# A change to a kernel

A Trainium2 kernel in raw Bass. Each change is traced through the code before it is run; then its result is given, and at the end why.

## The inputs

From the reference program:

~~~python
kernel_name = 'mk_hybrid_d2_jaxref_r8_0c78fb'
~~~

The reference program's inputs, by name, type and shape:

~~~text
L0_attn_a_x: float32 [4, 512, 128]
L0_attn_a_Wq: float32 [4, 128, 128]
L0_attn_a_Wk: float32 [4, 128, 128]
L0_attn_a_Wv: float32 [4, 128, 128]
L0_attn_a_Wo: float32 [4, 128, 128]
L0_attn_a_bo: float32 [4, 128]
L0_attn_a_ln1_g: float32 [4, 128]
L0_attn_a_ln1_b: float32 [4, 128]
L0_attn_a_W1: float32 [4, 128, 512]
L0_attn_a_b1: float32 [4, 512]
L0_attn_a_W2: float32 [4, 512, 128]
L0_attn_a_b2: float32 [4, 128]
L0_attn_a_ln2_g: float32 [4, 128]
L0_attn_a_ln2_b: float32 [4, 128]
L0_attn_b_w_attn: float32 [128, 384]
L0_attn_b_w_proj: float32 [128, 128]
L0_attn_b_embk: float32 [128, 8]
L0_attn_b_embv: float32 [128, 8]
L0_ffn_Wg: float32 [128, 8]
L0_ffn_bg: float32 [8]
L0_ffn_We: float32 [8, 128, 128]
L0_ffn_be: float32 [8, 128]
L1_attn_a_Wq: float32 [128, 128]
L1_attn_a_bq: float32 [128]
L1_attn_a_Wk: float32 [128, 128]
L1_attn_a_bk: float32 [128]
L1_attn_a_Wv: float32 [128, 128]
L1_attn_a_bv: float32 [128]
L1_attn_a_Wo: float32 [128, 128]
L1_attn_a_bo: float32 [128]
L1_attn_a_rel_k_emb: float32 [257, 8]
L1_attn_a_rel_v_emb: float32 [257, 8]
L1_attn_b_Wq: float32 [128, 128]
L1_attn_b_bq: float32 [128]
L1_attn_b_Wk: float32 [128, 128]
L1_attn_b_bk: float32 [128]
L1_attn_b_Wv: float32 [128, 128]
L1_attn_b_bv: float32 [128]
L1_attn_b_k_kernel: float32 [128, 256]
L1_attn_b_k_D: float32 [128]
L1_attn_b_ssm_kernel: float32 [128, 256]
L1_attn_b_D: float32 [128]
L1_attn_b_Wo: float32 [128, 128]
L1_attn_b_bo: float32 [128]
L1_ffn_wqkv: float32 [2, 128, 1536]
L1_ffn_q_scale: float32 [2, 64]
L1_ffn_k_scale: float32 [2, 64]
L1_ffn_wo: float32 [2, 512, 128]
L1_ffn_ln_g: float32 [2, 128]
L1_ffn_ln_b: float32 [2, 128]
L1_ffn_w1: float32 [2, 128, 682]
L1_ffn_b1: float32 [2, 682]
L1_ffn_w2: float32 [2, 341, 128]
L1_ffn_b2: float32 [2, 128]
~~~

## The kernel

This version passes the check below. Parts that the changes do not touch are left out, as marked.

~~~python
from contextlib import ExitStack
import concourse.bass as bass
from concourse import mybir
F32 = mybir.dt.float32
F32R = mybir.dt.float32r
ALU = mybir.AluOpType
ACT = mybir.ActivationFunctionType
AX = mybir.AxisListType
P = 128
C = 4
T = 512
NT = T // P
BANKS = 8
NEG = -1.0e30
EPS = 1e-5
DEPTH_A, DH_A, LOC, BUCKET = 4, 16, 4, 64
NB_A = T // BUCKET
HID_A = 4 * P
HEADS_R, D_R, QG = 16, 8, 8
GROUPS = T // QG
TILES = C * GROUPS
CHUNKS = TILES // 4
BATCH = 16
BATCHES = TILES // BATCH
SCORES, TURN, EMBED, CHOSEN = 6, 8, 10, 12
FOLDS, VALUES = ((24, 26), (18, 26)), 24
STEPS = TILES + BATCH + 2
assert STEPS % 2 == 0
ET_W = 2 * T - QG
EV_LO, EV_W = 2 * P, 3 * P
SEG, NEAR_W = 3 * P + QG, 6 * P + QG
EXPERTS = 8
DEPTH_W, HEADS_W, D_W, WIN = 2, 8, 64, 64
PAIRS = HEADS_W // 2
HID_W, HT_W = 341, 3
TAPS, DFT = 256, 384
FT = DFT // P
def columns(parts):
    at, out = 0, {}
    for name, width in parts:
        out[name] = (at, width)
        at += width
    return out, at
CONST, CONST_W = columns([
    ("ident", 128), ("mean", 128), ("ones", 128), ("pair_ones", 128), ("own_query", 128), ("fold", 128),
    ("zeros", 64), ("spread_mask", 16), ("repeat", 192), ("causal_query", 128), ("causal_rows", 248), ("diag_query", 128), ("local_mask", 256),
    ("swap_mask", 64), ("window_mask", 192), ("linear_mask", 64), ("lower", 64), ("eps", 4)])
EXACT_W = sum(CONST[name][1] for name in ("repeat", "causal_query", "causal_rows"))
WORK_W, LOW = 23328, 16168
WA, WA_W = columns([
    ("q_loc", 128), ("k_loc", 128), ("qkv", 256), ("o", 128), ("w1", HID_A), ("w2", HID_A),
    ("bo", 1), ("g1", 1), ("b1n", 1), ("b1", 4), ("b2", 1), ("g2", 1), ("b2n", 1)])
WE, WE_W = columns([("experts", EXPERTS * P), ("gate", EXPERTS), ("be", P), ("bg", EXPERTS)])
WR, WR_W = columns([("q", 128), ("k", 128), ("v", 128), ("o", 128), ("bq", 1), ("bk", 1), ("bv", 1), ("bo", 1)])
WW, WW_W = columns([
    ("q", 512), ("k", 512), ("v", 512), ("o", 512),
    ("w1a", HT_W * P), ("w1g", HT_W * P), ("w2", HT_W * P),
    ("qs", 1), ("ks", 1), ("g", 1), ("b", 1), ("b1a", HT_W), ("b1g", HT_W), ("b2", 1)])
WH, WH_W = columns([("q", 128), ("k", 128), ("v", 128), ("o", 128), ("kernels", 2 * TAPS),
                    ("bq", 1), ("bk", 1), ("bv", 1), ("bo", 1), ("k_D", 1), ("D", 1)])
# ... lines 61 to 72 stand in the diff
        self.src, self.via, self.dst = src, via, dst
        self.gain, self.table, self.name = gain, table, name
        self.u, self.tile = u, tile
STREAM = (("stream_done", 1, 1),)
def each(name, per, n=None):
    return tuple((name, per, i + 1) for i in range(n or per))
LAST_READ = {
    "enter": STREAM,
    "norm_mean": (("norm_centered", 1, 1),),
    "norm_scale": (("norm_rstd", 1, 1),),
    "a_project": (("a_local_copied", LOC + 1, LOC), ("a_local_copied", LOC + 1, LOC + 1)) + each("a_token_copied", 2),
    "a_context": (("a_q_turned", 1, 1), ("a_context_read", 1, 1)),
    "a_scores": each("a_scored", LOC),
    "a_turn": (("a_turned_act", 1, 1), ("a_turned_dve", 1, 1)),
    "a_values": (("a_normalised", 1, 1),),
    "a_out": (("a_heads", 1, 1),) + STREAM,
    "a_mlp": each("a_gelu", 4) + STREAM,
    "gate": (("gate_copied", 1, 1),),
    "gate_turn": each("gate_turned", C),
    "expert": tuple(("expert_scaled", 16, 2 * (4 * e + 3) + a + 1) for a in range(2) for e in range(2)),
    "expert_out": STREAM,
    "r_project": (("r_q_copied", 1, 1), ("r_keys_split", 1, 1), ("r_values_copied", 1, 1)),
    "r_out": STREAM,
    "w_rotate": (("w_sin", 1, 1),),
    "w_length": (("w_inverse", 1, 1),),
    "w_value": (("w_v_copied", 1, 1),),
    "w_scores": (("w_scored", 4, 3), ("w_scored", 4, 4)),
    "w_turn": (("w_turned_act", 1, 1), ("w_turned_dve", 1, 1)),
    "w_values": (("w_heads_copied", 1, 1),),
    "w_out": STREAM,
    "w_mlp": tuple((x, HT_W, j + 1) for j in range(HT_W) for x in ("w_gelu", "w_gated")) + STREAM,
    "h_kernels": (("h_taps", 1, 1),) + each("h_spectra", 4),
    "h_project": each("h_projected", 3),
    "h_turn": (("h_turned", 1, 1),),
    "h_forward": each("h_transformed", 2),
    "h_inverse": (("h_convolved", 1, 1),),
    "h_out": STREAM,
    "leave": (("token_out_done", 1, 1),)}
HELD = (6, 7)
SHORT = (0, 1, 2, 3, 4, 5)
def make_plan():
    plan, seen, released = [], {}, []
    banks, before, newest = [], [], [-1] * BANKS
    state = {"tile": 0, "stream": 0, "load": -1, "pool": range(BANKS)}
    lane_norm, lane_shift, lane_stream = [-1] * C, [-1] * C, [0] * C
    def add(kind, load=None, **more):
        n = seen.get(kind, 0)
        seen[kind] = n + 1
        lane = more.get("c", 0)
        if kind == "norm_mean":
            lane_norm[lane] += 1
        if kind == "shift":
            lane_shift[lane] += 1
# ... lines 126 to 132 stand in the diff
            step.tile = tuple(newest)
        for name, a, b in LAST_READ.get(kind, ()):
            b_ = min(HELD if kind == "w_values" else state["pool"], key=lambda one: (newest[one], one))
            banks.append(b_)
            before.append(newest[b_])
            newest[b_] = len(released)
            released.append((name, state["stream"] + 1 if name == "stream_done" else a * n + b))
        state["tile"] += len(LAST_READ.get(kind, ()))
        if kind in ("enter", "a_out", "a_mlp", "expert_out", "r_out", "w_out", "w_mlp", "h_out", "fold"):
            state["stream"] += 1
            lane_stream[lane] = state["stream"]
        plan.append(step)
        return step
    def weights():
        state["load"] += 1
        add("weights", name=LOADS[state["load"]])
    def norm(**how):
        for c in range(C):
            add("norm_mean", c=c, **how)
        for c in range(C):
            add("norm_scale", c=c, **how)
    def stage_a():
        first = dict(src="inner", via="norm", dst="normed", gain=("g1", "b1n"), table=WA)
        second = dict(src="inner", via="stream", dst="normed", gain=("g2", "b2n"), table=WA)
        weights()
        norm(**first)
        for layer in range(DEPTH_A):
            load = state["load"]
            for i in range(C * NT + 3):
                c, w = divmod(i, NT)
                if i == 0:
                    add("a_project", c=0)
                if i < C * NT:
                    add("a_scores", c=c, w=w, i=i)
                if i == 0:
                    add("a_linear", c=0)
                if w == 3 and c + 1 < C:
                    add("a_linear", c=c + 1)
                if 1 <= i <= C * NT:
                    add("a_turn", c=(i - 1) // NT, w=(i - 1) % NT, i=i - 1)
                if 2 <= i <= C * NT + 1:
                    add("a_values", c=(i - 2) // NT, w=(i - 2) % NT, i=i - 2)
                if w == 1 and c < C:
                    add("a_context", c=c)
                if w == 2 and c + 1 < C:
                    add("a_project", c=c + 1)
                if w == 2 and 1 <= c:
                    add("a_out", c=c - 1)
                if layer and i == 0:
                    add("norm_scale", c=2, **first)
                    add("norm_mean", c=3, **first)
                if layer and i == 1:
                    add("norm_scale", c=3, **first)
                if w == 3 and 1 <= c:
                    add("norm_mean", c=c - 1, **second)
                if w == 0 and 2 <= c:
                    add("norm_scale", c=c - 2, **second)
            add("norm_mean", c=3, **second)
            add("a_mlp", c=0)
            add("norm_scale", c=3, **second)
            add("a_mlp", c=1)
            if layer < DEPTH_A - 1:
                weights()
                if layer == 0:
                    add("tables", which=0)
                first["via"] = "stream"
                add("norm_mean", c=0, **first)
                add("a_mlp", c=2, load=load)
                add("norm_scale", c=0, **first)
                add("norm_mean", c=1, **first)
                add("a_mlp", c=3, load=load)
                add("norm_scale", c=1, **first)
                add("norm_mean", c=2, **first)
            else:
                add("a_mlp", c=2)
                add("a_mlp", c=3)
        for c in range(C):
            add("fold", c=c)
    def stage_e():
        weights()
        norm(src="outer", via="stream", dst="normed", gain=None, table=None)
        add("gate")
        if seen["gate"] == 2:
            add("tables", which=1)
        for c in range(C):
            for half in range(2):
                add("expert", c=c, half=half)
                if c == 0 and half == 0:
                    add("gate_turn")
            add("expert_out", c=c)
    def stage_r(which):
        weights()
        norm(src="outer", via="stream", dst="normed", gain=None, table=None)
        for c in range(C):
            add("r_project", c=c, which=which)
        add("core", which=which)
        for c in range(C):
            add("r_out", c=c, which=which)
    def stage_w():
        of_shifted = dict(src="shifted", via="shift", dst="normed", gain=("g", "b"), table=WW)
        weights()
        if seen.get("shift", 0) == 0:
            add("tables", which=2)
        for c in range(C):
            add("shift", c=c, via="norm")
        for layer in range(DEPTH_W):
            load = state["load"]
            state["pool"] = SHORT
            items = [(c, x, pt) for c in range(C) for pt in range(PAIRS) for x in ("q", "k")]
            slot, newest_in = [], {}
            for r, (c, x, pt) in enumerate(items):
                slot.append(next(one for one in ((c - 1) % C, c) if not slot or one != slot[-1]))
            def rotate(r):
                c, x, pt = items[r]
                add("w_rotate", c=c, x=x, pt=pt, which=slot[r])
            def length(r):
                c, x, pt = items[r]
                add("w_length", c=c, x=x, pt=pt, which=slot[r], i=r - newest_in.get(slot[r], r - C))
                newest_in[slot[r]] = r
            def scale(r):
                c, x, pt = items[r]
                add("w_scale", c=c, x=x, pt=pt, which=slot[r])
            def added(r):
                c, x, pt = items[r]
                add("w_add", c=c, x=x, pt=pt, which=slot[r])
            lane_items, lane_pairs = 2 * PAIRS, PAIRS * NT // 2
            for j in range(lane_items + 3):
                if j >= 3:
                    scale(j - 3)
                if j < lane_items:
                    rotate(j)
                    added(j)
                if 1 <= j <= lane_items:
                    length(j - 1)
                if j == lane_items:
                    for a in range(NT):
                        add("w_value", c=0, i=a)
            pairs = [(c, i, hp) for c in range(C) for hp in range(PAIRS) for i in range(0, NT, 2)]
            first, held = seen.get("w_scores", 0), None
# ... lines 272 to 280 stand in the diff
                    lane, i, hp = pairs[j]
                    add("w_scores", c=lane, i=i, hp=hp)
                if r < C * lane_items:
                    rotate(r)
                if j < len(pairs):
                    add("w_exps", c=lane, i=i, hp=hp)
                if 1 <= j <= len(pairs):
                    lane, i, hp = pairs[j - 1]
                    add("w_turn", c=lane, i=i, hp=hp)
                if r < C * lane_items:
# ... lines 291 to 296 stand in the diff
                    lane, i, hp = pairs[j - 2]
                    if i == 0:
                        held = add("w_values", c=lane, i=i, hp=hp, u=first + j - 2)
                    else:
                        add("w_values_on", c=lane, i=i, hp=hp, u=first + j - 2, tile=held)
                        add("w_heads", c=lane, hp=hp, tile=held)
                if c and at == 2:
                    add("w_out", c=c - 1)
                if 0 < c < C and at == 2:
                    add("shift", c=c - 1, via="stream")
                if 0 < c < C and at == 4:
                    add("norm_mean", c=c - 1, **of_shifted)
                if 0 < c < C and at == 6:
                    add("norm_scale", c=c - 1, **of_shifted)
            state["pool"] = range(BANKS)
            add("shift", c=3, via="stream")
            add("w_mlp", c=0)
            add("norm_mean", c=3, **of_shifted)
            add("w_mlp", c=1)
            add("norm_scale", c=3, **of_shifted)
            if layer < DEPTH_W - 1:
                weights()
                add("shift", c=0, via="stream")
                add("w_mlp", c=2, load=load)
                add("shift", c=1, via="stream")
                add("w_mlp", c=3, load=load)
                add("shift", c=2, via="stream")
                add("shift", c=3, via="stream")
            else:
                add("w_mlp", c=2)
                add("w_mlp", c=3)
        for c in range(C):
            add("fold", c=c)
    def stage_h():
        weights()
        add("h_kernels")
        norm(src="outer", via="stream", dst="normed", gain=None, table=None)
        for c in range(C):
            add("h_project", c=c)
        for conv in range(2):
            for c in range(C):
                add("h_turn", c=c, conv=conv)
                add("h_forward", c=c, conv=conv)
                if c:
                    add("h_inverse", c=c - 1, conv=conv)
            add("h_inverse", c=C - 1, conv=conv)
        for c in range(C):
            add("h_out", c=c)
    for c in range(C):
        add("enter", c=c)
    norm(src="outer", via="stream", dst="inner", gain=None, table=None)
    stage_a()
    stage_e()
    stage_r(0)
    stage_e()
    stage_r(1)
    norm(src="outer", via="stream", dst="inner", gain=None, table=None)
    stage_w()
    stage_h()
    norm(src="outer", via="stream", dst="inner", gain=None, table=None)
    stage_w()
    for c in range(C):
        add("leave", c=c)
    return plan, released, banks, before
class Tile:
    def __init__(self, which, G):
        self.which, self.G, self.g = which, G, G % BATCH
        self.at = which * TILES + G
        self.batch = G // BATCH
        self.lane, self.block = divmod(self.batch, NT)
        self.group = BATCH * self.block + self.g
        self.nk = NT if which else self.block + 1
        self.slot = G // QG % 3
        self.cols = slice(QG * (G % QG), QG * (G % QG + 1))
def halves_of(batch):
    first, second = 2 * batch % 3, (2 * batch + 1) % 3
    return (0, 64) if first < second else (64, 0)
def hybrid_network(nc, ins, scratch, out):
    plan, released, bank_of, tile_before = make_plan()
    ctx = ExitStack()
    with ctx:
# ... lines 378 to 462 left out
        at = WR_W + 2048 + T
# ... lines 464 to 497 left out
        def wt(step, table_, name, lo=0, width=None):
            a, w = table_[name]
            s = slots[step.load % 2]
# ... lines 501 to 511 left out
        def source_ready(eng, s, c):
            if s.via == "shift":
                eng.wait_ge(sem("shift_done"), C * s.shift + c + 1)
            elif s.via == "norm":
                eng.wait_ge(sem("norm_done"), C * (s.norm - (s.kind == "norm_mean")) + c + 1)
            else:
                eng.wait_ge(sem("stream_done"), s.updated[c])
        def reached(eng, name, count):
            if not isinstance(count, int) or count > 0:
                eng.wait_ge(sem(name), count)
# ... lines 522 to 534 left out
        def weights_here(eng, s):
            eng.wait_ge(sem(f"slot{s.load % 2}_loaded"), 16 * (s.load // 2 + 1))
        @block.sync
        def _(sp):
            stage_ends = {}
            for s in plan:
                if s.load >= 0 and s.kind not in ("weights", "tables"):
                    stage_ends[s.load] = s.stream + (s.kind in ("fold", "a_mlp", "expert_out", "r_out", "w_mlp", "h_out"))
            def tables(s):
                if s.which < 2:
# ... lines 545 to 575 left out
                    for j in range(2 * QG):
                        shift = QG - 1 - j % QG
                        sp.dma_start(key_table[D_R * j:D_R * j + D_R, 0:wide], ET8[0:D_R, shift:shift + wide])\
# ... lines 579 to 595 left out
            def weights(s):
                if s.load >= 2:
                    sp.wait_ge(sem("stream_done"), stage_ends[s.load - 2])
                src = ins["w" + s.name]
                sp.dma_start(slots[s.load % 2][:, 0:src.shape[1]], src).then_inc(sem(f"slot{s.load % 2}_loaded"), 16)
# ... lines 601 to 614 left out
            order = [s for s in plan if s.kind == "enter"] + [s for s in plan if s.kind == "weights"][:2]
            loads = {s.load: s for s in plan if s.kind == "weights"}
            for s in plan:
                if s.kind == "w_rotate" and s.load + 1 in loads and loads[s.load + 1] not in order:
                    order.append(loads[s.load + 1])
                if s.kind in ("weights", "tables", "leave", "w_rotate") and s not in order:
                    order.append(s)
            for s in order:
                {"tables": tables, "weights": weights, "enter": enter, "leave": leave, "w_rotate": w_rotate}[s.kind](s)
            sp.wait_ge(sem("out_written"), 16 * C)
        @block.tensor
        def _(pe):
# ... lines 627 to 639 left out
            def leave(s):
                pe.wait_ge(sem("stream_done"), s.stream - C + s.c + 1)
# ... lines 642 to 651 left out
            def a_project(s):
                pe.wait_ge(sem("norm_done"), C * s.norm + s.c + 1)
# ... lines 654 to 722 left out
            def a_mlp(s):
                pe.wait_ge(sem("norm_done"), C * s.norm + s.c + 1)
# ... lines 725 to 731 left out
            def gate(s):
                o = take(s.k)
                for c in range(C):
                    pe.wait_ge(sem("norm_done"), C * s.norm + c + 1)
# ... lines 736 to 760 left out
            def r_project(s):
                pe.wait_ge(sem("norm_done"), C * s.norm + s.c + 1)
# ... lines 763 to 769 left out
            def core(s):
# ... lines 771 to 782 left out
                def spread(t):
                    if t.g % 4 == 0:
                        Q = t.at // 4
                        pe.wait_ge(sem("r_spread"), 2 * Q + 2)
                        if s.which:
                            pe.wait_ge(sem("r_keys_spread"), 2 * (Q - CHUNKS) + 2)
                            reached(pe, "r_position_copied", 4 * folds_before(1, t.G + SCORES - 2))
# ... lines 790 to 804 left out
                def scores(t):
                    Q, o = t.at // 4, bank[t.G % 2]
                    reached(pe, "r_exp", t.at - 1)
                    mine = slice((t.g % 4) * P, (t.g % 4 + 1) * P)
                    for half, keys_ in ((0, KR_HI), (0, KR_LO), (1, KR_HI)):
                        mm(o[:, 0:t.nk * P], A4[:, half, Q % 2, mine], keys_[:, t.lane, 0:t.nk * P],
# ... lines 811 to 820 left out
                def turn(t):
                    pe.wait_ge(sem("r_normal"), t.at + 1)
                    reached(pe, "r_turn_copied", t.at - 1)
# ... lines 824 to 827 left out
                def embedded(t):
                    pe.wait_ge(sem("r_turn_copied"), t.at + 1)
                    reached(pe, "r_chosen", t.at - 1)
# ... lines 831 to 846 left out
                def values(T_):
# ... lines 848 to 850 left out
                    lane, block = divmod(k, NT)
# ... lines 852 to 855 left out
                    if part == 0:
                        pe.wait_ge(sem("r_values_spread"), 4 * (C * s.which + lane) + 4)
                        reached(pe, "r_head_copied", BATCHES * s.which + k)
# ... lines 859 to 864 left out
                def fold(T_):
                    for half, lag in enumerate(FOLDS[s.which]):
# ... lines 867 to 877 left out
                        else:
                            pe.wait_ge(sem("r_diagonal"), min(CHUNKS * 2, CHUNKS + (T_ - 4) // 4 + 1))
                            reached(pe, "r_position_copied", 4 * folds_before(s.which, T_))
# ... lines 881 to 902 left out
            def w_rotate(s):
                pe.wait_ge(sem("shift_done"), C * s.shift + s.c + 1)
# ... lines 905 to 910 left out
            def w_scores(s):
                pe.wait_ge(sem("w_scaled"), 8 * (s.n // 8) + 2 * s.hp + 2)
                banks = [take(s.k + a) for a in range(2)]
                for u in range(2):
                    i = s.i + u
                    lo = 0 if i else WIN
                    for a in range(2):
                        rows_ = slice(D_W * a, D_W * a + D_W)
                        last = mm(banks[a][:, 256 * u + WIN + lo:256 * u + 256], QW[rows_, s.hp, i * P:(i + 1) * P],
                                  KW[rows_, s.hp, i * P - WIN + lo:(i + 1) * P])
                        if u:
                            last.then_inc(tile_full, 1)
            def w_turn(s):
                pe.wait_ge(sem("w_weighed"), s.n + 1)
# ... lines 925 to 931 left out
            def head_values(s, o):
                pe.wait_ge(sem("w_turned_act"), s.u + 1)
                pe.wait_ge(sem("w_turned_dve"), s.u + 1)
                for u in range(2):
                    i = s.i + u
                    for blk in range(0 if i else 1, 2):
                        for a in range(2):
                            h = 2 * s.hp + a
# ... lines 940 to 943 left out
            def w_values(s):
                if s.hp == 0:
# ... lines 946 to 955 left out
            def w_mlp(s):
                pe.wait_ge(sem("norm_done"), C * s.norm + s.c + 1)
# ... lines 958 to 981 left out
            def h_project(s):
                pe.wait_ge(sem("norm_done"), C * s.norm + s.c + 1)
                for j, x in enumerate("kvq"):
                    mm(take(s.k + j)[:, :], wt(s, WH, x), normed[:, s.c, :]).then_inc(tile_full, 1)
            def h_turn(s):
                if s.conv == 0:
# ... lines 988 to 1021 left out
            for s in plan:
                if s.kind in parts:
                    parts[s.kind](s)
        @block.scalar
        def _(act):
# ... lines 1027 to 1109 left out
            def w_rotate(s):
                if s.c == 0 and s.pt == 0 and s.x == "q":
                    act.wait_ge(sem("norm_done"), C * (s.norm + 1))
                full(s.k)
                act.activation(SQW[:, s.which, :], tile_of(s.k)[:, :], ACT.Square).then_inc(sem("w_squared"), 1)
            def w_length(s):
# ... lines 1116 to 1119 left out
                reached(act, "w_scaled", s.n - s.i + 1)
# ... lines 1121 to 1139 left out
            def w_heads(s):
                act.wait_ge(sem("w_valued"), s.n + 1)
                copy(AW[:, s.hp, :], tile_of(s.tile.k)[:, :]).then_inc(sem("w_heads_copied"), 1)
# ... lines 1143 to 1168 left out
            for s in plan:
                if s.kind in parts:
                    parts[s.kind](s)
        @block.vector
        def _(dve):
# ... lines 1174 to 1215 left out
            def add_residual(s, k, stream, bias=None):
                o = full(k)[:, :]
                if bias is None:
                    step = dve.tensor_tensor(stream[:, s.c, :], o, stream[:, s.c, :], ALU.add)
                else:
                    step = dve.scalar_tensor_tensor(out=stream[:, s.c, :], in0=o, scalar=bias, in1=stream[:, s.c, :],
                                                    op0=ALU.add, op1=ALU.add)
                step.then_inc(sem("stream_done"), 1)
            def fold(s):
                dve.wait_ge(sem("stream_done"), s.stream)
# ... lines 1226 to 1364 left out
            def core(s):
# ... lines 1366 to 1371 left out
                def chosen(t):
                    half = t.G // QG % 2
                    dve.wait_ge(sem("r_embedded"), t.at + 1)
                    if t.G % QG == 0:
                        reached(dve, "r_folded", 2 * BATCHES * s.which + 2 * (t.batch - 1) + half + 1 if t.batch else 0)
# ... lines 1377 to 1391 left out
                def position_copy(T_):
                    for half, lag in enumerate(FOLDS[s.which]):
# ... lines 1394 to 1397 left out
                        lane, block = divmod(k, NT)
                        to = block * P + 64 * half
                        rows_ = slice(32 * lane, 32 * lane + 32)
# ... lines 1401 to 1409 left out
                def head_copy(T_):
# ... lines 1411 to 1416 left out
                    lane, block = divmod(k, NT)
                    places = [(0, 0, P)] if halves_of(k)[0] == 0 else [(0, 64, 64), (64, 0, 64)]
                    for to, src, n in places:
                        dst, o = centered[:, lane, block * P + to:block * P + to + n], bank[7][:, src:src + n]
# ... lines 1421 to 1438 left out
                add_residual(s, s.k, outer, wt(s, WR, "bo") if s.which else None)
            def w_rotate(s):
                t = 0 if s.x == "q" else 2
                if s.n == 0:
                    dve.wait_ge(sem("rotary_loaded"), 16)
                reached(dve, "w_scaled", s.n - 2)
                dve.wait_ge(sem("w_squared"), s.n + 1)
                dve.scalar_tensor_tensor(out=R1[:, s.n % 3, :], in0=full(s.k)[:, :], scalar=wt(s, WW, s.x + "s"),
                                         in1=rotary[:, t, :], op0=ALU.mult, op1=ALU.mult).then_inc(sem("w_cos"), 1)
                dve.scalar_tensor_tensor(out=RS[:, s.n % 3, :], in0=full(s.k)[:, :], scalar=wt(s, WW, s.x + "s"),
                                         in1=rotary[:, t + 1, :], op0=ALU.mult, op1=ALU.mult).then_inc(sem("w_sin"), 1)
            def w_scale(s):
                dve.wait_ge(sem("w_added"), s.n + 1)
                dve.wait_ge(sem("w_inverse"), s.n + 1)
                dve.scalar_tensor_tensor(out=(QW if s.x == "q" else KW)[:, s.pt, :], in0=RNW[:, s.which, :], scalar=1e12,
                                         in1=R1[:, s.n % 3, :], op0=ALU.min, op1=ALU.mult).then_inc(sem("w_scaled"), 1)
            def w_scores(s):
                small = small_w[:, s.n % 4]
                banks = [full(s.k + a) for a in range(2)]
                for u in range(2):
                    lo = 64 if s.i + u else P
                    for a in range(2):
                        one = 2 * u + a
                        dve.tensor_tensor_reduce(out=PW[:, s.n % 3, one, lo:256], in0=banks[a][:, 256 * u + lo:256 * u + 256],
                                                 in1=k_("window_mask")[:, lo - 64:192], scale=-8.0, scalar=3e38,
                                                 op0=ALU.add, op1=ALU.min, accum_out=small[:, one:one + 1])\
                            .then_inc(sem("w_scored"), 1)
            def w_turn(s):
                o = full(s.k + 1)
                dve.tensor_copy(TW[:, s.n % 2, 1], o[:, :]).then_inc(sem("w_turned_dve"), 1)
            def w_weigh(s):
                dve.wait_ge(sem("w_exp"), s.n + 1)
                dve.reciprocal(small_w[:, s.n % 4, 8:12], small_w[:, s.n % 4, 4:8]).then_inc(sem("w_inverted"), 1)
            def w_out(s):
                add_residual(s, s.k, inner)
            def w_mlp(s):
                for j in range(HT_W):
                    o = full(s.k + 2 * j + 1)[:, :]
                    dve.wait_ge(sem("w_gelu"), HT_W * s.n + j + 1)
                    dve.scalar_tensor_tensor(out=HW[:, s.n % 2, j, :], in0=o, scalar=wt(s, WW, "b1a", j, 1),
                                             in1=GW[:, s.n % 2, j, :], op0=ALU.add, op1=ALU.mult).then_inc(sem("w_gated"), 1)
                add_residual(s, s.k + 2 * HT_W, inner, wt(s, WW, "b2"))
            def h_forward(s):
                dve.wait_ge(sem("h_spectra"), 4)
                dve.wait_ge(sem("h_transformed"), 2 * (s.n + 1))
                for part, m in ((0, M1), (1, M2)):
                    last = dve.tensor_tensor(m[:, s.n % 2], bc(XH[:, s.n % 2, part, :].unsqueeze(1), [P, 2, DFT]),
                                             SPEC[:, s.conv], ALU.mult)
                last.then_inc(sem("h_multiplied"), 1)
            def h_inverse(s):
                k = KH[:, s.c, :]
                dve.scalar_tensor_tensor(out=k, in0=k, scalar=wt(s, WH, "D" if s.conv else "k_D"), in1=full(s.k)[:, :],
                                         op0=ALU.mult, op1=ALU.add).then_inc(sem("h_convolved"), 1)
                dve.wait_ge(sem("h_convolved"), s.n + 1)
                if s.conv == 0:
                    dve.tensor_tensor(k, k, VH[:, s.c, :], ALU.mult).then_inc(sem("h_kv"), 1)
                else:
                    dve.tensor_tensor(VH[:, s.c, :], k, QH[:, s.c, :], ALU.mult).then_inc(sem("h_gated"), 1)
            def h_out(s):
                add_residual(s, s.k, outer, wt(s, WH, "bo"))
            parts = dict(weights=lambda s: weights_here(dve, s), tables=tables, enter=enter, leave=leave, norm_mean=norm_mean, norm_scale=norm_scale, fold=fold, a_project=a_project,
                         a_linear=a_linear, a_context=a_context, a_scores=a_scores, a_turn=a_turn, a_values=a_values,
                         a_out=a_out, a_mlp=a_mlp, gate=gate, expert=expert, expert_out=expert_out, r_project=r_project,
                         core=core, r_out=r_out, w_rotate=w_rotate, w_scale=w_scale, w_scores=w_scores, w_turn=w_turn,
                         w_weigh=w_weigh, w_out=w_out, w_mlp=w_mlp, h_forward=h_forward, h_inverse=h_inverse, h_out=h_out)
            dve.wait_ge(sem("const_loaded"), 16)
            for s in plan:
                if s.kind in parts:
                    parts[s.kind](s)
        @block.gpsimd
        def _(pool):
            half = P // 2
            def norm_scale(s):
                if s.gain:
                    if s.affine == 0:
                        pool.memset(QL, 0.0).then_inc(sem("a_q_cleared"), 1)
                        pool.wait_ge(sem("a_q_cleared"), 1)
                    pool.wait_ge(sem("norm_scaled"), s.affine + 1)
                    a = streams[s.dst][:, s.c, :]
                    pool.tensor_scalar(a, a, wt(s, s.table, s.gain[1]), None, ALU.add).then_inc(sem("norm_done"), 1)
# ... lines 1519 to 1524 stand in the diff
                    pool.wait_ge(sem("first_cleared"), 1)
                if s.c == 0 and s.via == "norm":
                    for lane in range(C):
                        source_ready(pool, s, lane)
                    stage = s.n // (2 * DEPTH_W * C)
                    pool.memset(PW.rearrange("p a b t -> p (a b) t")[:, :, 0:P], 0.0).then_inc(sem("pad_cleared"), 1)
                    pool.wait_ge(sem("pad_cleared"), stage + 1)
                pool.tensor_copy(shifted[0:half, s.c, :], inner[0:half, s.c, :])
                pool.tensor_copy(shifted[half:P, s.c, 1:T], inner[half:P, s.c, 0:T - 1]).then_inc(sem("shift_done"), 1)
                pool.wait_ge(sem("shift_done"), s.n + 1)
            def gate(s):
                if s.n == 0:
                    pool.wait_ge(sem("value_table"), 32)
                    rows_ = value_table.rearrange("p (x d) -> p x d", d=D_R)
                    pool.tensor_tensor(rows_, rows_, bc(far_before[:, 0:D_R].unsqueeze(1), [P, EV_W, D_R]), ALU.subtract)\
                        .then_inc(sem("value_table_relative"), 1)
            def core(s):
                pool.wait_ge(sem("r_q_copied"), C * (s.which + 1))
                pool.wait_ge(sem("r_values_copied"), C * (s.which + 1))
                if s.which:
                    pool.memset(centered[:, :, :], 0.0).then_inc(sem("r_heads_cleared"), 1)
                pool.memset(VS, 0.0).then_inc(sem("r_values_cleared"), 1)
                pool.wait_ge(sem("r_values_cleared"), s.which + 1)
                def spread(t):
                    Q, half, first = t.at // 4, t.g % 2, t.group - t.g % 4
                    queries = (QR_HI, QR_LO)[half]
                    if t.g % 4 == 2 and t.G >= 8:
                        pool.wait_ge(sem("r_scores"), t.at - t.G % 4 - 4)
                    if t.g % 4 >= 2:
                        one_lane = queries[:, t.lane, first * QG:(first + 4) * QG]
                        pool.tensor_tensor(A4[:, half, Q % 2, :].rearrange("p (t h) -> p t h", h=HEADS_R),
                                           bc(one_lane.unsqueeze(2), [P, 4 * QG, HEADS_R]),
                                           bc(k_("spread_mask").unsqueeze(1), [P, 4 * QG, HEADS_R]), ALU.mult)\
                            .then_inc(sem("r_spread" if s.which == 0 else "r_keys_spread"), 1)
                    elif s.which:
                        if Q >= CHUNKS + 2:
                            pool.wait_ge(sem("r_repeated"), Q - 1)
                        by_token = queries[:, :, first * QG:(first + 4) * QG].rearrange("p l t -> p t l")
                        mask = k_("swap_mask")[:, HEADS_R * t.lane:HEADS_R * (t.lane + 1)].rearrange("p (l m) -> p l m", l=C)
                        wide = [P, 4 * QG, C, HEADS_R // C]
                        pool.tensor_tensor(AX4[:, half, Q % 2, :].rearrange("p (t l m) -> p t l m", t=4 * QG, l=C),
                                           bc(by_token.unsqueeze(3), wide), bc(mask.unsqueeze(1), wide), ALU.mult)\
                            .then_inc(sem("r_spread"), 1)
                def lane_values(T_):
                    lane, rest = divmod(T_ - (BATCH + 2), NT * BATCH)
                    if T_ == 0:
                        lane, rest = 0, 0
                    elif rest or not 1 <= lane < C:
                        return
                    if lane:
                        pool.wait_ge(sem("r_values"), BATCHES * s.which + NT * lane)
                    for i in range(4):
                        dst = VS[:, :, :, i, D_R * i:D_R * i + D_R].rearrange("p b s d -> p (b s) d")
                        src = VR[:, lane].rearrange("p b (s x) -> p (b s) x", s=4)[:, :, D_R * i:D_R * i + D_R]
                        if s.which:
                            step = pool.tensor_copy(dst, src)
                        else:
                            step = pool.tensor_tensor(dst, src, bc(far_before[:, 0:D_R].unsqueeze(1), [P, 4 * NT, D_R]), ALU.add)
                        step.then_inc(sem("r_values_spread"), 1)
                for T_, st in core_steps(s.which):
                    lane_values(T_)
                    st(spread, 0)
                    st(spread, -1)
            def w_weigh(s):
                pool.wait_ge(sem("w_inverted"), s.n + 1)
                row = PW[:, s.n % 3, :, 64:256]
                pool.tensor_tensor(row, row, bc(small_w[:, s.n % 4, 8:12].unsqueeze(2), [P, 4, 192]), ALU.mult).then_inc(sem("w_weighed"), 1)
            def w_add(s):
                pool.wait_ge(sem("w_cos"), s.n + 1)
                pool.wait_ge(sem(f"w_swapped{s.n % 3}"), 64 * (s.n // 3 + 1))
                pool.tensor_tensor(R1[:, s.n % 3, :], R1[:, s.n % 3, :], R2[:, s.n % 3, :], ALU.add).then_inc(sem("w_added"), 1)
            def h_forward(s):
                b = s.n % 2
                pool.wait_ge(sem("h_multiplied"), s.n + 1)
                pool.tensor_tensor(YH[:, b, 0, :], M1[:, b, 0, :], M2[:, b, 1, :], ALU.subtract).then_inc(sem("h_product"), 1)
                pool.tensor_tensor(YH[:, b, 1, :], M1[:, b, 1, :], M2[:, b, 0, :], ALU.add).then_inc(sem("h_product"), 1)
            parts = dict(weights=lambda s: weights_here(pool, s), norm_scale=norm_scale, shift=shift, gate=gate, core=core, w_weigh=w_weigh, w_add=w_add, h_forward=h_forward)
            pool.wait_ge(sem("const_loaded"), 16)
            for s in plan:
                if s.kind in parts:
                    parts[s.kind](s)
# ... lines 1606 to 1610 left out
        at, w = CONST[name]
# ... lines 1612 to 1711 left out
def kernel(**inputs):
# ... lines 1713 to 1718 left out
    aps = {name: nc.dram_tensor("in_" + name, a.shape, F32, kind="ExternalInput").ap() for name, a in arrays.items()}
    for pair in ("embk", "embv"):
        aps[pair] = [aps[pair + "0"], aps[pair + "1"]]
    scratch = [nc.dram_tensor(f"embv_padded{w}", (2 * T, D_R), F32, kind="Internal").ap() for w in range(2)]
    out = nc.dram_tensor("out", (C, T, P), F32, kind="ExternalOutput").ap()
# ... lines 1724 to 1726 left out
~~~

## The check

Each version is built for the chip and then run in the instruction-level simulator with its race detector on. The run must end, and the outputs must be finite and agree with the reference within bounds. A version can fail by a data race, a semaphore race, a deadlock, NaN or inf, wrong values, a read of memory that it has not written, or a refusal by the build. The simulator fills memory that was never written with NaN and refuses most reads of bytes that still belong to an earlier tile. The race detector takes semaphore waits and drains, with what follows from them, as order. Queue order serves between TensorE's matmuls and transposes, except in the row-tile case below; on another engine it does not order a compute instruction's write after an earlier compute instruction's read, whatever the distance. It also counts as data races, when nothing orders them, two engines on one PSUM bank and 32-partition quadrant, reads included; two matmuls from different row tiles of one tiling mode into one bank and quadrant; and two Pool instructions in which different Q7 cores both read or both write the same 16 partitions, the cores being counted from each operand's start partition. A wait on an engine's compute instruction covers its earlier compute instructions. Most reads of SBUF or PSUM bytes last written under another tensor's name are refused, padding included.

## Change 1, to the kernel above

~~~diff
--- before.py
+++ after.py
@@ -61,12 +61,12 @@
 SLOT = max(WA_W, WE_W, WR_W, WW_W, WH_W)
 LOADS = ["A0", "A1", "A2", "A3", "E", "R0", "E", "R1", "W0", "W1", "H", "W0", "W1"]
 class Step:
-    def __init__(self, kind, n, k, load, stream, norm, updated, shift, affine, rotations, c=0, w=0, i=0, half=0, which=0, conv=0,
+    def __init__(self, kind, n, k, load, stream, norm, updated, shift, affine, rotations, weighed, c=0, w=0, i=0, half=0, which=0, conv=0,
                  x="", pt=0, hp=0, src="", via="", dst="", gain=None, table=None, name="", u=0, tile=None):
         self.kind, self.n, self.k = kind, n, k
         self.load, self.stream, self.norm, self.shift = load, stream, norm, shift
         self.updated = updated
-        self.affine, self.rotations = affine, rotations
+        self.affine, self.rotations, self.weighed = affine, rotations, weighed
         self.c, self.w, self.i = c, w, i
         self.half, self.which, self.conv = half, which, conv
         self.x, self.pt, self.hp = x, pt, hp
@@ -126,7 +126,7 @@
         step = Step(kind, n, state["tile"], load=state["load"] if load is None else load, stream=state["stream"],
                     norm=lane_norm[lane], updated=tuple(lane_stream),
                     shift=lane_shift[lane], affine=seen.get("affine", 0),
-                    rotations=seen.get("w_add", 0), **more)
+                    rotations=seen.get("w_add", 0), weighed=seen.get("w_weigh", 0), **more)
         if kind == "norm_scale" and more["gain"]:
             seen["affine"] = seen.get("affine", 0) + 1
         if kind == "core":
@@ -272,9 +272,6 @@
             for j in range(len(pairs) + 3):
                 c, at = divmod(j, lane_pairs)
                 r = lane_items + j
-                if 1 <= j <= len(pairs):
-                    lane, i, hp = pairs[j - 1]
-                    add("w_weigh", c=lane, i=i, hp=hp)
                 if lane_items <= r - 1 < C * lane_items:
                     added(r - 1)
                 if j < len(pairs):
@@ -291,6 +288,9 @@
                     length(r)
                 if lane_items <= r - 2 < C * lane_items:
                     scale(r - 2)
+                if j < len(pairs):
+                    lane, i, hp = pairs[j]
+                    add("w_weigh", c=lane, i=i, hp=hp)
                 if c + 1 < C and at in (3, 4, 5, 6):
                     add("w_value", c=c + 1, i=at - 3)
                 if 2 <= j <= len(pairs) + 1:
@@ -1519,6 +1519,7 @@
                     pool.wait_ge(sem("norm_done"), C * s.norm + s.c + 1)
             def shift(s):
                 reached(pool, "w_added", s.rotations)
+                reached(pool, "w_weighed", s.weighed)
                 source_ready(pool, s, s.c)
                 if s.n == 0:
                     pool.memset(shifted[half:P, :, 0:1], 0.0).then_inc(sem("first_cleared"), 1)
~~~

### Trace

1. The hunks.
- Hunk 1: `Step` gains a field `weighed`.
- Hunk 2: `weighed=seen.get("w_weigh", 0)`, the number of `w_weigh` steps planned before this step.
- Hunk 3: removes `w_weigh` of pair j-1 from the head of trip j.
- Hunk 4: adds `w_weigh` of pair j to trip j, after `scale(r - 2)`. Touches DVE and Pool order, `PW[n%3]`, `small_w[n%4]`, `R1[n%3]`, `w_exp`, `w_inverted`, `w_weighed`, `w_added`.
- Hunk 5: Pool `shift` waits `w_weighed >= s.weighed`.

2. Numbers. `lane_items` = 8, `lane_pairs` = 4*4//2 = 8, 32 pairs, r = 8+j, j = 0..34. `w_weigh` is still added 32 times per layer in pair order, so `s.n` still equals the pair number. `lane, i, hp` are reassigned before `w_values` by `pairs[j - 2]`, and `w_out` uses `c`. `w_weigh` has no `LAST_READ` entry, so the bank plan is unchanged.

3. What does the move do to queue order? The old position was the first item of trip j+1; the new one is in trip j after `scale`. Between them lie `w_value`, `w_values`, `w_values_on`, `w_heads`, `w_out`, `shift`, `norm_mean`, `norm_scale`. On DVE, `w_weigh(j)` passes `w_out`, `norm_mean`, `norm_scale`. On Pool it passes `shift` and `norm_scale`. It stays before `added` of trip j+1 and after `scale(r-2)`, `w_turn(j-1)`, as before.

4. Can the earlier wait block forever? DVE `w_weigh(j)` does `wait_ge(sem("w_exp"), s.n + 1)`. `w_exps(j)` is planned earlier in trip j. Trip 0: w_scores 0, w_exps 0, w_weigh 0 waits 1. Trip 10 (c=1, at=2): w_weigh waits 11, then `w_out(0)`, `shift(0)`. Trip 31: waits 32. Pool waits `w_inverted >= n+1` from the DVE step of the same plan entry. The ACT body of `w_exps` is left out; it keeps its place in the plan. The consumer `w_turn(j)` in trip j+1 still follows. Every printed wait on `w_exp`, `w_inverted` or `w_weighed` points to the same or an earlier plan entry, so the move likely forms no cycle.

5. The new wait. In trip 10 of layer 0 `s.weighed` = 11, and Pool has itself issued those 11 increments before `shift`. After the loop it is 32; in the first shifts 0, which `reached` skips with `count > 0`. Always met by Pool's own earlier instructions.

6. Pool neighbours of `shift`. `tensor_copy(shifted[half:P, ...])` starts at partition 64, so core 0 handles partitions 64-79, which core 4 handles in a full-width instruction; the check counts that as a race unless ordered. New predecessor: `w_weigh(j)`, full width. `reached(pool, "w_weighed", s.weighed)` orders it. Successor: `added` of trip j+1, behind `pool.wait_ge(sem("shift_done"), s.n + 1)`. Without hunk 5 this pair would be open; with it, both sides are waited.

7. Pool `norm_scale` at at=6 now follows `w_weigh(j)`: both start at partition 0, over 128 partitions, on `normed` and `PW` respectively. Same core per partition, distinct tensors.

8. Did the reciprocal lean on DVE `w_out` or norm waits? It reads `small_w[n%4, 4:8]` after `w_exp >= n+1`. It overwrites `8:12`, last read by Pool `w_weigh(n-4)`. Chain: PE `w_turn(n-4)` waits `w_weighed >= n-3`; DVE `w_turn(n-4)` in trip n-3 takes `full(s.k + 1)`, before the reciprocal of trip n. For n=10: slot 2, earlier pair 6, turn in trip 7. That chain is untouched.

9. Did Pool `w_weigh` lean on `shift` or `norm_scale`? It rewrites `PW[n%3, :, 64:256]` after `w_inverted >= n+1`, which follows `w_exp` and DVE's `w_scores(n)` write through that wait. The `PW` memset in `shift` (c=0, via norm) precedes the loop and is followed by the `pad_cleared` wait on Pool.

10. Did later DVE steps lose knowledge? `w_out` and the norms now come after a wait on `w_exp >= j+1`, a gain. Steps in trip j+1 still follow both groups.

11. Did ordering carried by `w_inverted` shrink? Earlier, `w_inverted >= j+1` also covered DVE `w_out`, `norm_mean`, `norm_scale` of trip j, and `w_weighed` carried that to PE `w_turn(j)`. PE bank reuse goes through `take` and `released`, whose body is left out, with unchanged entries. Pool `shift` reads `inner` under `source_ready`; Pool `norm_scale` waits `norm_scaled`. `added(r)` in trip j+1 touches `R1[r%3]` after `w_cos >= n+1`, which covers earlier DVE work. PE `w_rotate` reads `shifted` under `shift_done`. The `w_weighed` chain now arrives one trip later with Pool's `shift`, and the `shift_done` wait stands on its own line.

12. Does `w_scores(n)` writing `PW[n%3]` stay after PE `w_turn(n-3)`'s read? DVE `w_turn(n-3)` in trip n-2 takes `full(s.k + 1)` earlier on the same queue; for n=31, pair 28, trip 29. Unmoved.

13. Weighing. No cycle, no count change, no new buffer or operand. The riskiest new access is Pool `w_weigh` directly before the partition-64 copies of `shift`, closed by `reached(pool, "w_weighed", s.weighed)`. The version should pass.

Verdict before the run: it passes the check (chance of passing: 87 in 100).

### Result

The version passed the check. It also gave the right result on a Trainium2 chip.

## Why change 1 passed

A near version failed with a data race:

~~~text
RaceCondition: Serialization hazard (Pool instruction with Q7 core 4 reading SBUF partitions 64-79 then Pool instruction with Q7 core 0 reading SBUF partitions 64-79): the earlier instruction is Pool instruction #497 and engine Pool is only synchronized with Pool instructions through #496 when the current instruction issues; two Q7 cores both reading, or both writing, the same 16 SBUF partitions at the same time can corrupt data and hang the Pool engine (seen on trn2 hardware). Make the Pool engine wait for the earlier instruction's completion before it issues the current one.
Earlier instruction:
[cut]
~~~

From that version to this one:

~~~diff
--- before.py
+++ after.py
@@ -62,10 +62,10 @@
 LOADS = ["A0", "A1", "A2", "A3", "E", "R0", "E", "R1", "W0", "W1", "H", "W0", "W1"]
 class Step:
-    def __init__(self, kind, n, k, load, stream, norm, updated, shift, affine, rotations, c=0, w=0, i=0, half=0, which=0, conv=0,
+    def __init__(self, kind, n, k, load, stream, norm, updated, shift, affine, rotations, weighed, c=0, w=0, i=0, half=0, which=0, conv=0,
                  x="", pt=0, hp=0, src="", via="", dst="", gain=None, table=None, name="", u=0, tile=None):
         self.kind, self.n, self.k = kind, n, k
         self.load, self.stream, self.norm, self.shift = load, stream, norm, shift
         self.updated = updated
-        self.affine, self.rotations = affine, rotations
+        self.affine, self.rotations, self.weighed = affine, rotations, weighed
         self.c, self.w, self.i = c, w, i
         self.half, self.which, self.conv = half, which, conv
@@ -127,5 +127,5 @@
                     norm=lane_norm[lane], updated=tuple(lane_stream),
                     shift=lane_shift[lane], affine=seen.get("affine", 0),
-                    rotations=seen.get("w_add", 0), **more)
+                    rotations=seen.get("w_add", 0), weighed=seen.get("w_weigh", 0), **more)
         if kind == "norm_scale" and more["gain"]:
             seen["affine"] = seen.get("affine", 0) + 1
@@ -1520,4 +1520,5 @@
             def shift(s):
                 reached(pool, "w_added", s.rotations)
+                reached(pool, "w_weighed", s.weighed)
                 source_ready(pool, s, s.c)
                 if s.n == 0:
~~~

The weak place is the Pool queue. In the old order, `w_weigh` stood at the head of a trip, before `added`, and `shift` opened with `reached(pool, "w_added", s.rotations)`. At j = 10 and 18 a wait on that later Pool instruction covered the `w_weigh` before it. At j = 26 no `added` is left after `w_weigh(25)`; there the order came through `source_ready`, since PE `w_turn(25)`, which waits for `w_weighed`, is planned before the `w_out` whose `stream_done` `shift` awaits.

The move puts `w_weigh(j)` after `added` in trip j. At `at == 2` (j = 10, 18, 26) it is the last Pool instruction before `shift`, and the `w_added` wait does not reach it. `stream_done` does not reach it either, since PE `w_turn(j)` is planned only in trip j+1.

`w_weigh` reads `PW` from partition 0, so core 4 reads partitions 64-79. `pool.tensor_copy(shifted[half:P, s.c, 1:T], inner[half:P, s.c, 0:T - 1])` starts at partition 64, so core 0 reads them. The near version's message names these cores and partitions, with #497 outstanding and Pool synchronized only through #496. The pair is cut, but the versions differ in effect only by the wait on `w_weighed` in `shift`, which ends the fault; this points to `w_weigh` and that copy.

The rule comes from the message: two Q7 cores must not both read, or both write, the same 16 partitions unordered. `reached(pool, "w_weighed", s.weighed)` closes it, with `s.weighed` = 11 at j = 10 of the first layer.

The Trainium skill, "GPSIMD Engine Reference", agrees that consecutive Pool instructions are no barrier between cores. The near version on a chip: not run.

The trace in hindsight. Step 6 decided it: it named cores 0 and 4 on partitions 64-79 and closed the pair with `reached(pool, "w_weighed", s.weighed)`. The near version's failure confirms that the pair is open without that wait. Its "Successor: `added` of trip j+1" is false at j = 26, where no `added` is left and the next Pool instruction is `w_weigh(27)`; the `shift_done` wait covers that too.

In step 11 "The `w_weighed` chain now arrives one trip later" holds for Pool's `shift`, which now follows `w_weigh(j)` in trip j; `w_weigh(j)` itself moved from trip j+1 to trip j, so `w_weighed` reaches j+1 one trip earlier in the plan.

Steps 4 and 11 rested on the left-out ACT `w_exps` and `take`; steps 8 and 12 on the left-out `full` and PE `w_turn` body; step 7 on `PW` and `normed` starting at partition 0, whose allocation is not printed. The pass settles these for the checked schedule.

To carry over. When a plan step with a Pool instruction is moved, list its new Pool neighbours, and where one has operands starting at a different partition (here `shifted[half:P]`), so that different cores both read or both write the same 16 partitions, check that a wait, direct or through other engines, or an explicit drain orders the two. A wait on an instruction that the move has made second to last no longer covers the pair.
